# A change to a kernel

A Trainium2 kernel in raw Bass. Each change is traced through the code before it is run; then its result is given, and at the end why.

## The inputs

From the reference program:

~~~python
kernel_name = 'mk_prb_d2_jaxref_r4_4eaf77'
~~~

The reference program's inputs, by name, type and shape:

~~~text
L0_attn_x: float32 [8, 512, 256]
L0_attn_W_qkv: float32 [256, 768]
L0_attn_b_qkv: float32 [768]
L0_ffn_centroids: float32 [8, 256]
L0_ffn_ln_g: float32 [8, 256]
L0_ffn_ln_b: float32 [8, 256]
L0_ffn_w1: float32 [8, 1024, 256]
L0_ffn_b1: float32 [8, 1024]
L0_ffn_w2: float32 [8, 256, 1024]
L0_ffn_b2: float32 [8, 256]
L1_attn_Wqkv_w: float32 [768, 256]
L1_attn_Wqkv_b: float32 [768]
L1_attn_conv_w: float32 [256, 256, 3]
L1_attn_conv_b: float32 [256]
L1_attn_out_w: float32 [256, 256]
L1_attn_out_b: float32 [256]
L1_ffn_U1: float32 [256, 64]
L1_ffn_V1: float32 [64, 1024]
L1_ffn_b1: float32 [1024]
L1_ffn_U2: float32 [1024, 64]
L1_ffn_V2: float32 [64, 256]
L1_ffn_b2: float32 [256]
~~~

## The kernel

This version passes the check below. Parts that the changes do not touch are left out, as marked.

~~~python
import concourse.bass as bass
from concourse import mybir
from contextlib import ExitStack
F32 = mybir.dt.float32
BF = mybir.dt.bfloat16
I32 = mybir.dt.int32
U32 = mybir.dt.uint32
ALU = mybir.AluOpType
ACT = mybir.ActivationFunctionType
AX = mybir.AxisListType
NB = 8
NT = 32
NE = 8
TM = 39
EPS = 1e-5
NEG = -(2.0 ** 127)
DOWN = dict(base=0, pattern=[[-1, 128]], channel_multiplier=1)
QP, KP = (0, 0, 0, 1, 1, 2), (0, 1, 2, 0, 1, 0)
class Waits:
    def __init__(self, engine):
        self.engine = engine
        self.passed = {}
    def wait_ge(self, sem, value):
        if value > self.passed.get(sem.name, 0):
            self.passed[sem.name] = value
            self.engine.wait_ge(sem, value)
class Unit:
    def __init__(self, n, kind, b, c):
        self.n, self.kind, self.b, self.c = n, kind, b, c
        self.causal = kind > 0
        self.buf = n % 3
        self.fill = n // 3 + 1
def layer1_order():
    order, a1, a2 = [], 0, 0
    while a2 < NB:
        if a1 < NB and a1 < a2 + 2:
            order += [(1, a1, 0), (1, a1, 1)]
            a1 += 1
        else:
            order += [(2, a2, 0), (2, a2, 1)]
            a2 += 1
    return order
UNITS0 = [Unit(n, 0, n // 2, n % 2) for n in range(16)]
UNITS1 = [Unit(n, kind, b, c) for n, (kind, b, c) in enumerate(layer1_order(), 16)]
NUM = {(u.kind, u.b, u.c): u.n for u in UNITS0 + UNITS1}
QK = {}
for _u in UNITS0 + UNITS1:
    for _z in ((0, 1) if _u.kind < 2 else (0,)):
        QK[_u.n, _z] = len(QK) + 1
VN = {}
for _u in UNITS0 + UNITS1:
    if _u.kind < 2:
        VN[_u.kind, _u.b, _u.c] = len(VN) + 1
BEFORE_K = {}
_last = None
for _u in UNITS0 + UNITS1:
    if _u.kind < 2:
        BEFORE_K[_u.n], _last = _last, _u
def packs_of(u):
    if u.causal:
        return [(0, (0, 1, 2, 3)), (1, (0, 1)), (1, (2, 3))] + [(qb, (j,)) for j in range(4) for qb in (2, 3)]
    return [(qb, (j,)) for j in range(4) for qb in range(4)]
def s1_uses(u):
    return 2 * (len(packs_of(u)) + 1)
S1_BASE = {}
_n = 0
for _u in UNITS0 + UNITS1:
    S1_BASE[_u.n] = _n
    _n += s1_uses(_u)
LAYER1 = S1_BASE[16]
GROUPS = ((0,), (1, 2, 3), (4, 5, 6, 7))
GROUP = {_b: _i for _i, _g in enumerate(GROUPS) for _b in _g}
def s1_bank(k):
    return k % 2 if k < LAYER1 else (k - LAYER1 + 1) % 3
def exps_of(u, kb):
    return (4, 4, 2, 1)[kb] if u.causal else 4
def exps_before(u, g, kb):
    before = 512 + 22 * (u.n - 16) if u.causal else 32 * u.n
    return before + sum(exps_of(u, k % 4) for k in range(4 * g + kb))
TOPS = {}
_n = 0
for _u in UNITS0:
    for _g in range(2):
        TOPS[_u.n, _g] = _n + len(packs_of(_u))
        _n += len(packs_of(_u)) + 1
for _u in UNITS1:
    for _g in range(2):
        _n += len(packs_of(_u))
        TOPS[_u.n, _g] = _n + 2 * (_u.n - 16) + _g
def bank_of(u, z):
    return 2 if u.n < 18 else (0, 1, 0)[z]
def interleave(lanes):
    live = [True] * len(lanes)
    k = 0
    while any(live):
        for z, (g, every) in enumerate(lanes):
            if live[z] and k % every == 0:
                try:
                    next(g)
                except StopIteration:
                    live[z] = False
        k += 1
def none():
    return iter(())
def steps(n):
    for _ in range(n):
        yield
def weave(e, *lanes):
    if e.counts is None:
        COUNTS.append([sum(1 for _ in g) + 1 for g in lanes])
        return
    counts = e.counts.pop(0)
    order = sorted(((i + 0.5) / n, z) for z, n in enumerate(counts) for i in range(n))
    for _, z in order:
        next(lanes[z], None)
def take(lane, n):
    for _ in range(n):
        if next(lane, 0) == 0:
            return
        yield
def chain(*lanes):
    for lane in lanes:
        yield from lane
def layer0(e):
    u = UNITS0
    weave(e, chain(e.norms(0), e.project_unit(u[0]), e.project_unit(u[1]), e.affinities(0), steps(20)),
          chain(steps(24), e.norms(1), e.affinities(1)), e.bias2())
    e.attention_init()
    weave(e, e.maxp(u[0]), chain(e.norms(2), e.affinities(2)), chain(e.twices(0), e.twices(1), e.twices(2)))
    first, second = e.experts(0), e.experts(1)
    for i in range(16):
        lanes = [e.expp(u[i])]
        if i < 15:
            lanes.append(e.maxp(u[i + 1]))
        if i < 14:
            lanes.append(e.pre0(u[i + 2]))
        if i < NB:
            lanes.append(e.base(i))
        if i == 0:
            lanes += [chain(e.route(), e.scatter()), e.weights(0)]
        if 1 <= i < 8:
            lanes.append(take(first, 34 if i < 7 else 60))
        if i == 8:
            lanes.append(e.weights(1))
        if 9 <= i < 15:
            lanes.append(take(second, 34 if i < 14 else 60))
        weave(e, *lanes)
    e.layer0_end()
def ffn(e):
    e.ffn_begin()
    interleave([(e.gathers(0), 1)])
    interleave([(e.gathers(1), 1), (e.joined(0), 1)])
    e.ffn_parts()
    for b in range(-1, NB - 2):
        lanes = [(e.far(b), 1)] if b >= 0 else []
        if b >= 1:
            lanes.append((e.tail(b - 1), 1))
        lanes.append((e.near(b + 1), 2))
        if b < 1:
            lanes.append((e.gathers(b + 3), 1))
        for z in {-1: (1,), 0: (2, 3)}.get(b, (b + 3,)):
            if z < NB:
                lanes.append((e.joined(z), 1))
        if 0 <= b and b + 4 < NB:
            lanes.append((e.gathers(b + 4), 1))
        if b >= 0:
            lanes.append((e.ones_rows(b), 4))
        if b == NB - 3:
            lanes.append((e.pre1(UNITS1[0]), 1))
        interleave(lanes)
    interleave([(e.far(NB - 2), 1), (e.tail(NB - 3), 1), (e.near(NB - 1), 2), (e.pre1(UNITS1[1]), 1)])
    e.causal_masks()
    interleave([(e.far(NB - 1), 1), (e.tail(NB - 2), 1)])
    last = e.tail(NB - 1)
# ... lines 175 to 186 left out
class Memory:
    def __init__(self, nc, ctx):
# ... lines 189 to 209 left out
        self.MB = [ps("Ma"), ps("Mb"), self.S1[2]]
# ... lines 211 to 229 left out
        self.cT = NM[:, 2048:3076].rearrange("p (c n) -> p c n", c=2)
# ... lines 231 to 248 left out
        self.xTd = nc.dram_tensor("xTd", (NB, 128, 2, 512), F32).ap()
# ... lines 250 to 324 left out
class Signals:
    def __init__(self, nc, ctx):
# ... lines 327 to 331 left out
        self.d_x = [sem(f"d_x{b}") for b in range(NB)]
# ... lines 333 to 381 left out
        self.ct_mm, self.ct_done = sem("ct_mm"), sem("ct_done")
# ... lines 383 to 385 left out
class Engine:
# ... lines 387 to 449 left out
    def base(self, b):
# ... lines 451 to 453 left out
        yield from steps(16)
    def add_norm(self, b, k): pass
    def pre0(self, u):
# ... lines 457 to 459 left out
        yield from self.project_unit(u)
        yield from steps(9)
# ... lines 462 to 473 left out
    def bias2(self):
        return steps(3)
    def route(self):
        self.route_bank = self.bank()
        yield from self.routing()
    def routing(self):
        return steps(46)
    def scatter(self):
        return steps(32)
    def experts(self, p):
        self.experts_begin(p)
        self.fetch(p, 0)
        self.fetch(p, 1)
        yield
        yield from self.lead(p, 0)
        yield from self.rise(p, 0)
        yield from self.lead(p, 1)
        if p == 0:
            self.fetch(p, 2)
        for t in range(TM):
            ahead = t + 3 - p
            if ahead < TM:
                self.fetch(p, ahead)
            self.turn(p, t, self.bank())
            yield
            if t + 1 < TM:
                yield from self.rise(p, t + 1)
            if t + 2 < TM:
                yield from self.lead(p, t + 2)
            i = self.bank()
            for h in range(2):
                self.down(p, t, h, i)
                yield
    def lead(self, p, t):
        if p == 0:
            self.head(t, self.bank())
            yield
    def rise(self, p, t):
        i = self.bank()
        for c in range(2):
            self.up(p, t, c, i)
            yield
    def experts_begin(self, p): pass
    def fetch(self, p, t): pass
    def head(self, t, i): pass
    def up(self, p, t, c, i): pass
    def turn(self, p, t, i): pass
    def down(self, p, t, h, i): pass
    def maxp(self, u):
        return self.maxima(u) if u.causal else self.maxp0(u)
    def maxp0(self, u):
        return steps(s1_uses(u))
    def maxima(self, u):
        for g in range(2):
            for qb, js in packs_of(u):
                self.top(u, g, qb, js)
                next(self.chain, None)
                yield
            self.chain = self.shift(u, g)
        if u.n == 47:
            yield from self.chain
    def shift(self, u, g):
        yield
        yield
        self.turn_m(u, g)
        self.split_m(u, g)
        yield
        self.rows(u, g)
        yield
    def top(self, u, g, qb, js): pass
    def turn_m(self, u, g): pass
    def split_m(self, u, g): pass
    def rows(self, u, g): pass
    def gathers(self, b):
        return steps(4)
    def joined(self, b):
        return steps(18)
    def near(self, b):
        return steps(4)
    def far(self, b):
        return steps(8)
    def tail(self, b):
        return steps(4)
    def ones_rows(self, b):
# ... lines 558 to 604 stand in the diff
    def part(self, u, z, k): pass
    def high1(self, u, z): pass
    def rest(self, u, z): pass
    def fan1(self, u, z): pass
    def values(self, u): pass
    def turn_c(self, u, c): pass
    def keep_c(self, u, c): pass
    def convolve(self, u, i): pass
    def fin1(self, u):
        if u.kind != 2 or u.c != 1:
            return
        yield from steps(6)
        for c in range(2):
            self.turn_f(u, c)
            yield
            self.keep_f(u, c)
            yield
        yield from steps(4)
        for h in range(2):
            self.out(u, h)
            yield
            self.add_out(u, h)
            yield
        self.store(u)
    def turn_f(self, u, c): pass
    def keep_f(self, u, c): pass
    def out(self, u, h): pass
    def add_out(self, u, h): pass
    def store(self, u): pass
    def expp(self, u):
        if u.causal:
            yield from self.exponentials(u)
            return
        for g in range(2):
            for kb in range(4):
                for j0 in range(4):
                    self.scores(u, g, kb, j0, 1, 0)
                    if self.late is not None and j0 >= 1:
                        yield from self.finish()
                    yield
                self.late = (u, g, kb)
        if u.n == 15:
            yield from self.finish()
    def exponentials(self, u):
        for g in range(2):
            for kb in range(4):
                n0 = 128 * kb
                per = (1, 1, 2, 4)[kb]
                for j0 in range(0, 4, per):
                    self.scores(u, g, kb, j0, per, n0)
                    self.products()
                    yield
                self.due.append([2, u, g, kb])
        if u.n == 47:
            for _ in range(8):
                self.products()
                yield
    def products(self):
        for d in self.due:
            d[0] -= 1
        while self.due and self.due[0][0] == 0:
            _, u, g, kb = self.due.pop(0)
            self.product(u, g, kb)
            if kb == 3:
                self.closing = self.close1(u, g)
        next(self.closing, None)
    def close1(self, u, g):
        yield
        self.copy_o(u, g)
        yield
        yield
        self.turn_o(u, g)
        yield
        self.divide(u, g)
        yield
    def copy_o(self, u, g): pass
    def turn_o(self, u, g): pass
    def divide(self, u, g): pass
    def finish(self):
        (u, g, kb), self.late = self.late, None
        self.product(u, g, kb)
        if kb == 3:
            yield
            yield from self.close(u, g)
    def scores(self, u, g, kb, j0, per, n0): pass
    def product(self, u, g, kb): pass
    def close(self, u, g):
        return steps(1)
class TensorE(Engine):
# ... lines 694 to 697 left out
    def mbank(self, i, sem, value):
        if self.mfree[i] is not None:
            self.e.wait_ge(*self.mfree[i])
        self.mfree[i] = (sem, value)
        return self.m.MB[i]
# ... lines 703 to 707 left out
    def turn_x(self, b, c, i):
        e, m, s = self.e, self.m, self.s
        M = self.mbank(i, s.xT_done, 2 * b + c + 1)
# ... lines 711 to 713 left out
    def affinity(self, b, i):
        e, m, s = self.e, self.m, self.s
        M = self.mbank(i, s.af_done, b + 1)
# ... lines 717 to 724 left out
    def project0(self, u, z, i):
# ... lines 726 to 731 left out
        if z < 2:
            M = self.mbank(i, s.rr_done, QK[u.n, z])
            self.query_key(u, z, m.xTb, M)
        else:
            M = self.mbank(i, s.v_done, VN[0, u.b, u.c])
# ... lines 737 to 781 left out
    def s1_free(self, k):
# ... lines 783 to 786 left out
        if k == LAYER1 + 2:
            e.wait_ge(s.qs_done, NB)
# ... lines 789 to 827 left out
    def turn_o(self, u, g):
        e, m, s = self.e, self.m, self.s
        M = self.mbank(1, s.ctx_done, 2 * (u.n - 16) + g + 1)
# ... lines 831 to 834 left out
    def routing(self):
        e, m, s = self.e, self.m, self.s
        yield from steps(8)
        M = self.mbank(self.route_bank, s.counts, 1)
# ... lines 839 to 843 left out
        yield from steps(38)
# ... lines 845 to 848 left out
    def head(self, t, i):
        e, m, s = self.e, self.m, self.s
        self.regs[t] = self.raw.value_load(m.texp[0:1, t:t + 1], min_val=0, max_val=NE - 1)
        M = self.mbank(i, s.hT_done, t + 1)
# ... lines 853 to 857 left out
    def up(self, p, t, c, i):
        e, m, s = self.e, self.m, self.s
        n = p * TM + t
        if c == 0:
            if p:
                self.regs[t] = self.raw.value_load(m.texp[0:1, t:t + 1], min_val=0, max_val=NE - 1)
            self.mbank(i, s.up_done, n + 1)
# ... lines 865 to 868 left out
        z = self.nc.tensor.matmul(m.MB[i][:, :], m.hT[t % 2][:, c, :],
# ... lines 870 to 872 left out
    def turn(self, p, t, i):
        e, m, s = self.e, self.m, self.s
        n = p * TM + t
        M = self.mbank(i, s.turn_done, n + 1)
# ... lines 877 to 881 left out
    def down(self, p, t, h, i):
        e, m, s = self.e, self.m, self.s
        n = p * TM + t
        if h == 0:
            self.mbank(i, s.y_done, n + 1)
            e.wait_ge(s.turn_done, n + 1)
        M = m.MB[i]
# ... lines 889 to 903 left out
        e.wait_ge(s.y_done, 2 * TM)
        e.wait_ge(*self.mfree[2])
    def near(self, b):
        e, m, s = self.e, self.m, self.s
        for c in range(2):
            M = self.mbank(0, s.nT_done, 2 * b + c + 1)
            e.wait_ge(s.xn_done, NB + b + 1)
            self.turn4(M, m.XN[b % 2], c).then_inc(s.nT_mm, 1)
            yield
        M = self.mbank(0, s.p_res, b + 1)
        e.wait_ge(s.nT_done, 2 * b + 2)
        e.wait_ge(s.d_l1, 144)
        for cc in range(2):
            t = self.nc.tensor.matmul(M[:, :], m.U1[:, cc, :], m.XT[:, cc, 512 * b:512 * b + 512],
                                      start=(cc == 0), stop=(cc == 1))
        t.then_inc(s.p_mm, 1)
        yield
        yield
    def far(self, b):
        e, m, s = self.e, self.m, self.s
        p = m.PT[b % 2]
        e.wait_ge(s.p_lo, b + 1)
        e.wait_ge(s.p_dup, b + 1)
        e.wait_ge(s.v1_parts, 1)
        for f in range(8):
            k = 8 * b + f
            if k >= 3:
                e.wait_ge(s.gelu, k - 2)
            for z, (vv, pp) in enumerate(((m.VA, 0), (m.VA, 1), (m.VB, 2))):
                t = self.nc.tensor.matmul(m.hb[k % 3][:, :], vv[:, f * 128:(f + 1) * 128], p[:, pp, :],
                                          start=(z == 0), stop=(z == 2))
            t.then_inc(s.v1_mm, 1)
            if f % 2 == 1 and f >= 3:
                self.second(b, f - 3)
                self.second(b, f - 2)
            yield
    def second(self, b, f):
        e, m, s = self.e, self.m, self.s
        k, h = 8 * b + f, f % 2
        e.wait_ge(s.gelu, k + 1)
        if f < 2 and b >= 2:
            e.wait_ge(s.qs_done, b - 1)
        self.nc.tensor.matmul(m.qb[b % 2][64 * h:64 * h + 64, :], m.U2[:, f, :], m.HT[k % 4],
                              start=(f < 2), stop=(f >= 6), skip_group_check=True).then_inc(s.u2_mm, 1)
    def tail(self, b):
        e, m, s = self.e, self.m, self.s
        self.second(b, 6)
        self.second(b, 7)
        yield
        yield
        for h in range(2):
            M = self.mbank(1, s.y2_add, 2 * b + h + 1)
            e.wait_ge(s.qs_done, b + 1)
            for k in range(2):
                t = self.nc.tensor.matmul(
                    M[:, k * 256:(k + 1) * 256], m.QS[b % 2][:, (2 * h + k) * 128:(2 * h + k + 1) * 128], m.V2,
                    start=True, stop=True)
            t.then_inc(s.y2_mm, 1)
            yield
    def part(self, u, z, k):
        e, m, s, b = self.e, self.m, self.s, u.b
        xT = m.XT[:, :, 512 * b:512 * b + 512]
        i = bank_of(u, z)
        if k == 0:
            e.wait_ge(s.d_l2, 96)
            e.wait_ge(s.nT_done, 2 * b + 2)
            self.mbank(i, *((s.rr_done, QK[u.n, z]) if z < 2 else (s.v_done, VN[1, b, u.c])))
        M = m.MB[i]
        if z < 2:
            off = 256 * z + 128 * u.c
            t = self.nc.tensor.matmul(M[:, :], m.WQ[:, k, off:off + 128], xT[:, k, :], start=(k == 0), stop=(k == 1))
            if k == 1:
                t.then_inc(s.qk_mm, 1)
        else:
            off = 512 + 128 * u.c
            for cc in range(2):
                t = self.nc.tensor.matmul(
                    M[:, k * 128:(k + 1) * 128], xT[:, cc, k * 128:(k + 1) * 128], m.WQ[:, cc, off:off + 128],
                    start=(cc == 0), stop=(cc == 1))
            if k == 3:
# ... lines 984 to 990 stand in the diff
        e, m, s, b, c = self.e, self.m, self.s, u.b, u.c
        if i == 0:
            self.mbank(0, s.rr_done, QK[u.n, 0])
            e.wait_ge(s.ct_done, 2 * b + 2)
            e.wait_ge(s.pads, 1)
        k, cc = i // 2, i % 2
        t = self.nc.tensor.matmul(m.MB[0][:, :], m.CW[:, i, c * 128:c * 128 + 128], m.cT[:, cc, k:k + 512],
                                  start=(i == 0), stop=(i == 5))
        if i == 5:
            t.then_inc(s.qk_mm, 1)
    def layer1_init(self):
        e, s = self.e, self.s
        e.wait_ge(s.gelu, 64)
        e.wait_ge(s.qs_done, NB)
    def turn_f(self, u, c):
        e, m, s, b = self.e, self.m, self.s, u.b
        M = self.mbank(1, s.ft_done, 2 * b + c + 1)
        e.wait_ge(s.ctx_done, 2 * (u.n - 16) + 2)
        self.turn4(M, m.CTX[2], c).then_inc(s.ft_mm, 1)
    def out(self, u, h):
        e, m, s, b = self.e, self.m, self.s, u.b
        M = self.mbank(0, s.out_add, 2 * b + h + 1)
        e.wait_ge(s.ft_done, 2 * b + 2)
        for k in range(2):
            for cc in range(2):
                t = self.nc.tensor.matmul(
                    M[:, k * 256:(k + 1) * 256], m.c2T[:, cc, (2 * h + k) * 128:(2 * h + k + 1) * 128],
                    m.OW[:, cc, :], start=(cc == 0), stop=(cc == 1))
        t.then_inc(s.out_mm, 1)
class VectorE(Engine):
    def begin(self):
        nc, e, m, s = self.nc, self.e, self.m, self.s
        self.own = 0
        self.s1 = 0
        self.rstds = 0
        nc.vector.memset(m.bt, 0.0).then_inc(s.b_zero, 1)
        for ka in m.KA:
            nc.vector.memset(ka[96:99, :, :], 1.0)
        for t in m.V0:
            nc.vector.memset(t[:, :, :, 16:17], 1.0)
        nc.vector.memset(m.PV[:, :], 0.0).then_inc(s.att_ready, 1)
    def mark(self, instruction):
        instruction.then_inc(self.s.v_own, 1)
        self.own += 1
        return self.own
    def moments(self, t):
        m = self.m
        a = self.mark(self.nc.vector.bn_stats(m.sts[:, t, :], m.X[:, t, :]))
        self.e.wait_ge(self.s.v_own, a)
        return self.mark(self.nc.vector.bn_aggr(m.mv[:, t, :], m.sts[:, t, :]))
    def stats(self, b, k):
        self.e.wait_ge(self.s.d_x[b], 16)
        self.last = self.moments(4 * b + k)
    def seed0(self, i, j):
        nc, e, m, s, mark = self.nc, self.e, self.m, self.s, self.mark
        lo, hi = 4 * GROUPS[i][0], 4 * GROUPS[i][-1] + 4
        nu, w, y = m.nu[:, lo:hi], m.nt[:, lo:hi], (m.rs, m.rs2)[j][:, lo:hi]
        if j == 0:
            e.wait_ge(s.v_own, self.last)
            a = mark(nc.vector.tensor_scalar(nu, m.mv[:, lo:hi, 1], EPS, None, ALU.add))
            e.wait_ge(s.v_own, a)
        else:
            e.wait_ge(s.nu0, i + 1)
        a = mark(nc.vector.tensor_scalar(w.bitcast(I32), nu.bitcast(I32), 1, None, ALU.arith_shift_right))
        e.wait_ge(s.v_own, a)
        nc.vector.tensor_scalar(y.bitcast(I32), w.bitcast(I32), -1.0, 1597463007.0,
                                ALU.mult, ALU.add).then_inc(s.seed0[j], 1)
    def normal(self, b, k):
        e, m, s, t = self.e, self.m, self.s, 4 * b + k
        e.wait_ge(s.rstd0[0], GROUP[b] + 1)
        if b >= 2:
            e.wait_ge(s.xT_mm, 2 * b - 2)
        x = self.nc.vector.tensor_scalar(m.xn[b % 2][:, k, :], m.X[:, t, :], m.mv[:, t, 0:1], m.rs[:, t:t + 1],
                                         ALU.subtract, ALU.mult)
        if k == 3:
            x.then_inc(s.xn_done, 1)
    def affinity(self, b, i):
        m, s = self.m, self.s
        self.e.wait_ge(s.af_mm, b + 1)
        self.nc.vector.tensor_copy(m.AF[:, 4 * b:4 * b + 4, :],
                                   m.MB[i][:, 0:32].rearrange("p (k e) -> p k e", k=4)).then_inc(s.af_done, 1)
    def seed(self, var, y, lo, hi, after):
# ... lines 1073 to 1086 left out
        yield from steps(3)
        return n
    def norm(self, b, xn):
# ... lines 1090 to 1094 left out
        n = yield from self.seed(m.mv[:, 4 * b:4 * b + 4, 1], m.rs[:, 4 * b:4 * b + 4], 4 * b, 4 * b + 4, a)
# ... lines 1096 to 1110 left out
    def project0(self, u, z, i):
        m = self.m
        if z < 2:
            self.residue(u, z, m.MB[i], m.BQK[:, 2 * z + u.c:2 * z + u.c + 1])
        else:
            self.value(u, m.MB[i])
# ... lines 1117 to 1153 left out
        M = m.S1[s1_bank(k)]
# ... lines 1155 to 1183 left out
    def divide(self, u, g):
        nc, e, m, s = self.nc, self.e, self.m, self.s
        i = 2 * (u.n - 16) + g
        mo = m.MB[1][:, :].rearrange("p (k j d) -> p k j d", k=4, j=4)
# ... lines 1188 to 1217 left out
    def routing(self):
# ... lines 1219 to 1227 left out
        e.wait_ge(s.af_done, NB)
        e.wait_ge(s.xT_mm, 2 * NB)
        e.wait_ge(s.d_h0, 16 * NB)
# ... lines 1231 to 1254 left out
        a1 = mark(v.tensor_copy(flat(m.wi), m.MB[self.route_bank][:, 0:256]))
        v.tensor_copy(flat(m.tot), m.MB[self.route_bank][:, 256:512]).then_inc(s.counts, 1)
# ... lines 1257 to 1350 left out
    def head(self, t, i):
# ... lines 1352 to 1358 left out
        for c in range(2):
            y = nc.vector.tensor_scalar(
                m.hT[t % 2][:, c, :], m.MB[i][:, c * 128:(c + 1) * 128],
                m.GB[:, bass.ds(r, 1), c:c + 1], m.GB[:, bass.ds(r, 1), 2 + c:3 + c], ALU.mult, ALU.add)
        y.then_inc(s.hT_done, 1)
    def joined(self, b):
# ... lines 1365 to 1379 left out
        yield from self.norm(b, m.XN[b % 2])
    def ffn_parts(self):
# ... lines 1382 to 1401 left out
        v.memset(m.cT[:, :, 0:1], 0.0)
        v.memset(m.cT[:, :, 513:514], 0.0).then_inc(s.pads, 1)
    def near(self, b):
# ... lines 1405 to 1411 left out
        nc.vector.tensor_tensor(m.Pr, m.MB[0][:, :], p[:, 0, :], ALU.subtract).then_inc(s.p_res, 1)
# ... lines 1413 to 1420 left out
    def tail(self, b):
# ... lines 1422 to 1424 left out
        for h in range(2):
            tg = m.X[:, 4 * b + 2 * h:4 * b + 2 * h + 2, :]
            e.wait_ge(s.y2_mm, 2 * b + h + 1)
            e.wait_ge(s.xn_done, NB + b + 1)
            nc.vector.tensor_tensor(tg, tg, m.MB[1][:, :].rearrange("p (k n) -> p k n", k=2),
# ... lines 1430 to 1438 left out
    def layer1_init(self):
        nc, e, m, s = self.nc, self.e, self.m, self.s
        e.wait_ge(s.y2_mm, 2 * NB)
        e.wait_ge(s.qs_done, NB)
        nc.vector.memset(m.KA[0][96:99, :, :], 1.0)
        nc.vector.memset(m.PV[:, :], 0.0).then_inc(s.att_ready, 1)
    def rest(self, u, z):
        m, c = self.m, u.c
        if u.kind == 1:
            self.residue(u, z, m.MB[bank_of(u, z)], m.BQK[:, 2 * z + c:2 * z + c + 1])
        else:
            self.residue(u, z, m.MB[0], m.CB[:, c:c + 1])
    def values(self, u):
        self.value(u, self.m.MB[bank_of(u, 2)])
    def add_out(self, u, h):
# ... lines 1454 to 1457 left out
        nc.vector.tensor_tensor(tg, tg, m.MB[0][:, :].rearrange("p (k n) -> p k n", k=2),
                                ALU.add).then_inc(s.out_add, 1)
class ScalarE(Engine):
    def begin(self):
        self.s2 = 0
    def turn_x(self, b, c, i):
# ... lines 1464 to 1471 left out
        self.nc.scalar.copy(m.xTb[:, c, :], m.MB[i][:, :]).then_inc(s.xT_done, 1)
# ... lines 1473 to 1494 left out
    def project0(self, u, z, i):
        m = self.m
        if z < 2:
            self.high(u, z, m.MB[i], m.BQK[:, 2 * z + u.c:2 * z + u.c + 1])
# ... lines 1499 to 1512 left out
        before = BEFORE_K[u.n] if z else (UNITS0 + UNITS1)[u.n - 1] if u.n else None
# ... lines 1514 to 1519 left out
    def scores(self, u, g, kb, j0, per, n0):
# ... lines 1521 to 1527 left out
        elif u.causal:
            e.wait_ge(s.x2_base, NB)
            e.wait_ge(s.p_mm, NB)
# ... lines 1531 to 1536 left out
    def copy_o(self, u, g):
# ... lines 1538 to 1541 left out
        nc.scalar.copy(m.O[:, :], m.PV[:, :]).then_inc(s.pv_read, 1)
    def routing(self):
# ... lines 1544 to 1547 left out
        yield from steps(45)
    def experts_begin(self, p):
        e, s = self.e, self.s
        e.wait_ge(s.tex, 1)
        e.wait_ge(s.d_h0, 16 * NB)
        e.wait_ge(s.d_b1, 16)
        if p == 0:
            self.regs = {}
    def up(self, p, t, c, i):
        e, m, s, n = self.e, self.m, self.s, p * TM + t
        if c == 0:
            return
        self.regs[t] = self.raw.value_load(m.texp[0:1, t:t + 1], min_val=0, max_val=NE - 1)
        e.wait_ge(s.up_mm, n + 1)
        if n >= 2:
            e.wait_ge(s.turn_mm, n - 1)
        self.nc.scalar.copy(m.AA[n % 2], m.MB[i][:, :]).then_inc(s.up_done, 1)
    def turn(self, p, t, i):
        e, m, s, n = self.e, self.m, self.s, p * TM + t
        e.wait_ge(s.turn_mm, n + 1)
        if n:
            e.wait_ge(s.y_mm, n)
        for k in range(4):
            x = self.nc.scalar.activation(
                m.AT[:, k, :], m.MB[i][:, k * 128:(k + 1) * 128], ACT.Relu,
                bias=m.B1T[:, bass.ds(self.regs[t], 1), 4 * p + k:4 * p + k + 1])
        x.then_inc(s.turn_done, 1)
    def down(self, p, t, h, i):
        e, m, s, n = self.e, self.m, self.s, p * TM + t
        if h == 0:
            return
        e.wait_ge(s.y_mm, n + 1)
        if n >= 2:
            sems, before = (s.d_y, n - 2) if n - 2 < TM else (s.d_ya, n - 2 - TM)
            e.wait_ge(sems[before % 2], 16 * (before // 2 + 1))
        self.nc.scalar.copy(m.Y[n % 2], m.MB[i][:, 0:256]).then_inc(s.y_done, 1)
    def ffn_begin(self):
        self.e.wait_ge(self.s.pv_mm, 128)
    def near(self, b):
        nc, e, m, s = self.nc, self.e, self.m, self.s
        p = m.PT[b % 2]
        for c in range(2):
            e.wait_ge(s.nT_mm, 2 * b + c + 1)
            nc.scalar.copy(m.XT[:, c, 512 * b:512 * b + 512], m.MB[0][:, :]).then_inc(s.nT_done, 1)
            yield
        e.wait_ge(s.p_mm, b + 1)
        if b >= 2:
            e.wait_ge(s.v1_mm, 8 * b - 8)
        nc.scalar.copy(p[:, 0, :], m.MB[0][:, :]).then_inc(s.p_hi, 1)
        yield
        yield
        e.wait_ge(s.p_hi, b + 1)
        nc.scalar.copy(p[64:128, 2, :], p[64:128, 0, :]).then_inc(s.p_dup, 1)
    def far(self, b):
        nc, e, m, s = self.nc, self.e, self.m, self.s
        for f in range(8):
            k = 8 * b + f
            e.wait_ge(s.v1_mm, k + 1)
            if k >= 4:
                e.wait_ge(s.u2_mm, k - 3)
            nc.scalar.activation(m.HT[k % 4], m.hb[k % 3][:, :], ACT.Gelu_apprx_tanh,
                                 bias=m.FBI[:, f:f + 1]).then_inc(s.gelu, 1)
            yield
    def tail(self, b):
        e, m, s = self.e, self.m, self.s
        e.wait_ge(s.u2_mm, 8 * b + 8)
        if b >= 2:
            e.wait_ge(s.y2_mm, 2 * b - 2)
        self.nc.scalar.copy(m.QS[b % 2], m.qb[b % 2][:, :]).then_inc(s.qs_done, 1)
        yield from steps(4)
    def high1(self, u, z):
        m, c = self.m, u.c
        self.e.wait_ge(self.s.d_l2, 96)
        if u.kind == 1:
            self.high(u, z, m.MB[bank_of(u, z)], m.BQK[:, 2 * z + c:2 * z + c + 1])
        else:
            self.high(u, z, m.MB[0], m.CB[:, c:c + 1])
    def keep_c(self, u, c):
        e, m, s, b = self.e, self.m, self.s, u.b
        e.wait_ge(s.ct_mm, 2 * b + c + 1)
# ... lines 1628 to 1634 stand in the diff
        if b:
            e.wait_ge(s.out_mm, 2 * b)
        self.nc.scalar.copy(m.c2T[:, c, :], m.MB[1][:, :]).then_inc(s.ft_done, 1)
class GpSimdE(Engine):
    def begin(self):
        g, e, m, s = self.nc.gpsimd, self.e, self.m, self.s
        self.own = 0
        self.rstds = 0
        self.idle = set()
        g.memset(m.ident[:, :], 0.0).then_inc(s.consts, 1)
        e.wait_ge(s.consts, 1)
        g.affine_select(out=m.ident[:, :], in_=m.ident[:, :], compare_op=ALU.not_equal, fill=1.0,
                        **DOWN).then_inc(s.consts, 1)
        for t, pattern, cm in ((m.io8, [[1, NE]], 0), (m.ioT, [[1, TM]], 0), (m.tok, [[128, NT]], 1)):
            g.iota(t[:, :], pattern=pattern, base=0, channel_multiplier=cm,
                   allow_small_or_imprecise_dtypes=True).then_inc(s.consts, 1)
        g.memset(m.z39[:, :], 0).then_inc(s.consts, 1)
        g.iota(m.pid[:, :], pattern=[[0, 1]], base=0, channel_multiplier=1,
               allow_small_or_imprecise_dtypes=True).then_inc(s.consts, 1)
    def mark(self, instruction):
        instruction.then_inc(self.s.g_own, 1)
        self.own += 1
        return self.own
    def iterate(self, y, nu, w, w2):
        g, e, s = self.nc.gpsimd, self.e, self.s
        for i in range(3):
            a = self.mark(g.tensor_tensor(w, y, y, ALU.mult))
            e.wait_ge(s.g_own, a)
            a = self.mark(g.tensor_tensor(w2, w, nu, ALU.mult))
            e.wait_ge(s.g_own, a)
            a = self.mark(g.tensor_scalar(w, w2, -0.5, 1.5, ALU.mult, ALU.add))
            e.wait_ge(s.g_own, a)
            x = g.tensor_tensor(y, y, w, ALU.mult)
            if i < 2:
                e.wait_ge(s.g_own, self.mark(x))
            yield x
    def newton(self, y, lo, hi):
        e, m, s = self.e, self.m, self.s
        yield from steps(3)
        self.rstds += 1
        e.wait_ge(s.seed, self.rstds)
        for i, x in enumerate(self.iterate(y, m.nu[:, lo:hi], m.nt[:, lo:hi], m.nw[:, lo:hi])):
            if i == 2:
                x.then_inc(s.rstd, 1)
            yield
    def newton0(self, i, j):
        g, e, m, s = self.nc.gpsimd, self.e, self.m, self.s
        lo, hi = 4 * GROUPS[i][0], 4 * GROUPS[i][-1] + 4
        nu, w, w2, rs, rs2 = m.nu[:, lo:hi], m.nt[:, lo:hi], m.nw[:, lo:hi], m.rs[:, lo:hi], m.rs2[:, lo:hi]
        e.wait_ge(s.seed0[j], i + 1)
        for x in self.iterate((rs, rs2)[j], nu, w, w2):
            pass
        if j == 0:
            x.then_inc(s.rstd0[0], 1)
            e.wait_ge(s.rstd0[0], i + 1)
            self.mark(g.tensor_scalar(m.rsb[:, lo:hi], rs, 1.0, None, ALU.add))
            a = self.mark(g.tensor_tensor(w, m.mv[:, lo:hi, 0], rs, ALU.mult))
            b = self.mark(g.tensor_tensor(w2, rs, rs, ALU.mult))
            e.wait_ge(s.g_own, a)
            self.mark(g.tensor_scalar(m.bsb[:, lo:hi], w, -1.0, None, ALU.mult))
            e.wait_ge(s.g_own, b)
            a = self.mark(g.tensor_tensor(w2, w2, m.mv[:, lo:hi, 1], ALU.mult))
            e.wait_ge(s.g_own, a)
            g.tensor_scalar(nu, w2, EPS, None, ALU.add).then_inc(s.nu0, 1)
        else:
            e.wait_ge(s.g_own, self.mark(x))
            self.mark(g.tensor_tensor(m.rsa[:, lo:hi], rs, rs2, ALU.mult))
            g.tensor_tensor(m.bsa[:, lo:hi], m.bsb[:, lo:hi], rs2, ALU.mult).then_inc(s.rstd0[1], 1)
    def project0(self, u, z, i):
        if z < 2:
            self.low(u, z)
    def low(self, u, z):
        g, e, m, s = self.nc.gpsimd, self.e, self.m, self.s
        i = QK[u.n, z]
        e.wait_ge(s.rr_done, i)
        g.tensor_copy(m.spl[:, z, 1, :], m.rr[:, :]).then_inc(s.mid_done, 1)
        e.wait_ge(s.mid_done, i)
        g.tensor_tensor(m.spl[:, z, 2, :], m.rr[:, :], m.spl[:, z, 1, :], ALU.subtract).then_inc(s.lo_done, 1)
    def close(self, u, g):
        yield
# ... lines 1715 to 1720 left out
    def routing(self):
        g, e, m, s = self.nc.gpsimd, self.e, self.m, self.s
        e.wait_ge(s.d_h0, 16 * NB)
# ... lines 1724 to 1727 left out
        yield from steps(46)
# ... lines 1729 to 1775 left out
    def causal_masks(self):
        g, e, m, s = self.nc.gpsimd, self.e, self.m, self.s
        e.wait_ge(s.nT_mm, 2 * NB - 2)
# ... lines 1779 to 1786 left out
    def joined(self, b):
        yield from steps(8)
        yield from self.newton(self.m.rs[:, 4 * b:4 * b + 4], 4 * b, 4 * b + 4)
        yield from steps(4)
    def tail(self, b):
        e, m, s = self.e, self.m, self.s
        yield from steps(4)
# ... lines 1794 to 1798 left out
    def rest(self, u, z):
        self.low(u, z)
class SyncE(Engine):
    def begin(self):
# ... lines 1803 to 1808 left out
        for b in range(1, NB):
# ... lines 1810 to 1822 left out
    def load_x(self, b):
        e, m, s = self.e, self.m, self.s
        e.wait_ge(s.d_xT, 16 * (NB - 1))
        e.wait_ge(s.af_mm, NB)
# ... lines 1827 to 1831 left out
    def fan(self, u, z):
# ... lines 1833 to 1846 left out
        for j, part in enumerate(of):
            self.start(to[16 * j:16 * j + 16, :, :], part, s.d_f[z][u.buf])
        if u.kind == 1 and z == 1:
            self.start(m.ks[2 * u.b + u.c], m.spl[:, 1, :, :], s.d_ks)
    def maxp0(self, u):
        for g in range(2):
            yield from steps(len(packs_of(u)))
# ... lines 1854 to 1862 left out
    def scatter(self):
        e, m, s = self.e, self.m, self.s
        yield from steps(32)
# ... lines 1866 to 1896 left out
    def fan1(self, u, z):
        self.fan(u, z)
# ... lines 1899 to 1902 left out
    def end(self):
        self.e.wait_ge(self.s.d_out, 16 * NB)
# ... lines 1905 to 1933 left out
def kernel(**inputs):
    import numpy as np
    import concourse.bacc as bacc
    from concourse.bass_utils import run_bass_kernel_spmd
# ... lines 1938 to 1979 left out
~~~

## The check

Each version is built for the chip and then run in the instruction-level simulator with its race detector on. The run must end, and the outputs must be finite and agree with the reference within bounds. A version can fail by a data race, a semaphore race, a deadlock, NaN or inf, wrong values, a read of memory that it has not written, or a refusal by the build. The simulator fills memory that was never written with NaN and refuses most reads of bytes that still belong to an earlier tile.

## Change 1, to the kernel above

~~~diff
--- before.py
+++ after.py
@@ -558,47 +558,50 @@
         return steps(2 if b < 4 else 0)
     def pre1(self, u):
         if u.kind == 1:
+            self.part(u, 0, 0)
+            yield
+            self.part(u, 0, 1)
+            yield
+            self.high1(u, 0)
+            self.part(u, 1, 0)
+            yield
+            self.rest(u, 0)
+            self.part(u, 1, 1)
+            yield
+            self.high1(u, 1)
+            yield
+            self.rest(u, 1)
+            self.fan1(u, 0)
+            yield
+            yield
+            self.fan1(u, 1)
             yield from steps(3)
-            self.part(u, 0, 0)
-            yield
-            self.part(u, 0, 1)
-            yield
-            self.high1(u, 0)
-            yield
-            self.rest(u, 0)
-            self.part(u, 1, 0)
-            yield
-            self.part(u, 1, 1)
-            yield
-            self.fan1(u, 0)
-            self.high1(u, 1)
-            yield
-            self.rest(u, 1)
-            yield
             for k in range(4):
                 self.part(u, 2, k)
-                if k == 1:
-                    self.fan1(u, 1)
+                yield
                 yield
             self.values(u)
             return
-        soon = u.c or u.b not in (0, NB - 1)
-        yield from steps(3 if u.c else 1 if soon else 6)
         if u.c == 0:
-            for c in range(2):
-                self.turn_c(u, c)
-                yield
-                self.keep_c(u, c)
-                yield
+            if u.b in (0, NB - 1):
+                yield from steps(6)
+            self.turn_c(u, 0)
+            yield
+            self.keep_c(u, 0)
+            self.turn_c(u, 1)
+            yield
+            self.keep_c(u, 1)
+            yield
         for i in range(6):
             self.convolve(u, i)
-            if i == 3:
+            if i == 4:
                 self.fan1(u, 1)
-            if soon or i % 2:
+            if u.c or i % 2:
                 yield
         self.high1(u, 0)
         yield
         self.rest(u, 0)
+        yield
         yield
         self.fan1(u, 0)
         yield
@@ -984,7 +987,7 @@
                 t.then_inc(s.v_mm, 1)
     def turn_c(self, u, c):
         e, m, s, b = self.e, self.m, self.s, u.b
-        M = self.mbank(0, s.ct_done, 2 * b + c + 1)
+        M = self.mbank(c, s.ct_done, 2 * b + c + 1)
         e.wait_ge(s.ctx_done, 2 * (NUM[1, b, 1] - 16) + 2)
         self.turn4(M, m.CTX[b % 2], c).then_inc(s.ct_mm, 1)
     def convolve(self, u, i):
@@ -1628,7 +1631,7 @@
         e.wait_ge(s.pads, 1)
         if b:
             e.wait_ge(s.qk_mm, QK[NUM[2, b - 1, 1], 0])
-        self.nc.scalar.copy(m.cT[:, c, 1:513], m.MB[0][:, :]).then_inc(s.ct_done, 1)
+        self.nc.scalar.copy(m.cT[:, c, 1:513], m.MB[c][:, :]).then_inc(s.ct_done, 1)
     def keep_f(self, u, c):
         e, m, s, b = self.e, self.m, self.s, u.b
         e.wait_ge(s.ft_mm, 2 * b + c + 1)
~~~

### Trace

1. The diff, hunk by hunk.
- `pre1`, kind 1: the leading `steps(3)` goes. `part(u,1,0)` now comes before `rest(u,0)`, and `part(u,1,1)` still before `high1(u,1)`. The fans move, three empty steps follow `fan1(u,1)`, and each value part takes two yields. It touches `MB[bank_of(u,z)]`, `rr_done`, `qk_mm`, `v_done` and `spl`.
- `pre1`, kind 2: `turn_c`/`keep_c` are overlapped, the leading delays change, `fan1(u,1)` moves to i == 4, and one yield is added after `rest`.
- `turn_c`: bank 0 becomes bank c, with semaphore `ct_done`.
- `keep_c`: reads `MB[c]`.

2. `turn_c`/`keep_c` data. TensorE writes `MB[c]` and raises `ct_mm`; ScalarE's `keep_c` waits `ct_mm >= 2b+c+1` and copies `MB[c]`. The release recorded for that bank is `(ct_done, 2b+c+1)`. For b=0 the values are 1 and 2, for b=3 7 and 8, for b=7 15 and 16. The copy into `cT` has the same shape as before, and a ScalarE read of PSUM is legal. `convolve` at i == 0 still has `e.wait_ge(s.ct_done, 2 * b + 2)`. No race is found here.

3. What `mbank` demands. It waits on the release left by the bank's last user, then records the new one. That orders accesses, but TensorE blocks if the release comes later in the common issue order. Every engine walks the same generators, so a wait is harmless if it names an earlier event. A wait naming a later event is safe only if the releasing engine can get there without anything that TensorE issues after that wait. The question is which waits now point forward.

4. Units 16 and 17: `bank_of` gives 2 for all z when `u.n < 18`. `part(u,1,0)` records `rr_done, QK[u,1]` on bank 2 but first waits `(rr_done, QK[u,0])`, which VectorE's `rest(u,0)` raises. Before, `rest(u,0)` preceded `part(u,1,0)`; now it is one step later. For unit 16 the interleave has lanes far(5), tail(4), near(6), ones_rows, pre1. Round 2 runs `part(1,0)` on TensorE and round 3 runs `rest(0)`. In round 3 TensorE would issue tail's h=1 matmul (`y2_mm` 10), behind the blocked part. If VectorE's tail reaches h=1 in round 3, it waits `y2_mm >= 10` ahead of `rest(0)`, which closes a cycle. VectorE's yields before its loop are in omitted lines 1422-1424, so this stays a possibility.

5. Positions in layer 1. The layer 1 calls (lines 175-186) are omitted. `layer0` pairs `expp(i)`, `maxp(i+1)`, `pre0(i+2)`, and `chain`/`closing` state fits the same pairing, which is taken as likely. A causal expp has 2*(4+4+2+1)=22 yields, count 23. maxp has 2*11=22, count 23. If layer 1 weaves its lanes as `layer0` does, lane step i sits at (i+0.5)/n.

6. Where `turn_o` falls. Group 1's kb=3 entry is appended on the 23rd call. In the next unit, step 0 brings it to 1 and step 1 to 0, and `product` and the first `close1` step run. Step 2 is `copy_o`, step 3 is empty, step 4 is `turn_o`, step 5 is `divide`. The positions are 4.5/23=0.196 and 5.5/23=0.239. For group 0 the append is on entry to step 11, product at 12, `turn_o` at 15 (0.674), `divide` at 16 (0.717).

7. Kind 1, old code, count 15: `part(u,1,0)` at 6.5/15=0.433 and `rest(u,1)` at 9.5/15=0.633. Bank 1 was taken and released between 0.239 and 0.674, so it missed both `turn_o` windows. That agreement supports the assumed pairing.

8. Kind 1, new code. Yields: part00 (step 0), part01 (1), high0+part10 (2), rest0+part11 (3), high1(1) (4), rest1+fan0 (5), then an empty step, fan1(1) and its delay, and eight value yields: 18 in all, count 19. `part(u,1,0)` is at 2.5/19=0.132 and `rest(u,1)` at 5.5/19=0.289. `turn_o` at 0.196 now falls inside the interval.

9. Running unit 19 during unit 17's exponentials, with n >= 18 so bank 1. At 0.132 TensorE sets `mfree[1] = (rr_done, QK[19,1])`. At 0.184 it issues `part(19,1,1)`. At 0.196 `M = self.mbank(1, s.ctx_done, 2 * (u.n - 16) + g + 1)` for unit 16, g=1 waits `rr_done >= QK[19,1]`. VectorE raises that only in `rest(19,1)` at 0.289. Can VectorE reach it? Its maxp lane has its own `top` at 0.196, after expp in the tie order, and another at 0.239. Each maximum needs a score matmul that TensorE issues after the blocked `turn_o`. VectorE's `divide` at 0.239 also needs `turn_o`'s result, since its `mo` is `m.MB[1]`. VectorE's queue is strict FIFO, as the Trainium skill's PSUM page says, so `rest(19,1)` cannot overtake `divide`. TensorE waits on VectorE and VectorE on TensorE: a cycle.

10. Does some wait order let VectorE escape? `divide` alone closes the cycle, whatever `top` does. A hidden layer-1 lane order that delayed pre1 could avoid it, but no hunk changes one.

11. Kind 2 with c=0, middle b: 10 yields, count 11. `turn_c(1)` is at 1.5/11=0.136, `keep_c(1)` at 2.5/11=0.227. On these assumed positions `turn_o` at 0.196 waits `ct_done`, again forward. ScalarE's exponential of step 4 was fed before `turn_o`, and its next is at 0.239, after `keep_c(1)`, so this one gets through. For b=7, `steps(6)` gives count 17; `turn_c(0)` at 0.382 follows the `divide` at 0.239 that its `ctx_done` wait needs.

12. Fans: `fan1(u,0)` still follows `rest(u,0)`, and in kind 1 `fan1(u,1)` follows `rest(u,1)`. Nothing is read before it is produced.

13. Weighing. The bank change itself is well guarded. The kind 1 reordering holds bank 1 across `turn_o` while its release lies behind `divide` in VectorE's order, and units 16/17 carry a second possible cycle on bank 2, met earlier if real. Both end in the same kind of stop. The remaining doubt is the omitted layer-1 lane order. The forecast is a deadlock.

Verdict before the run: it deadlocks (chance of passing: 17 in 100).

### Result

The version deadlocked.

~~~text
DeadlockException: Deadlock detected!
simulate(): machine quiescent with 54 timeline(s) still parked — deadlock:
  core 0 I-19002: parked on SemWait { wait: SyncWait { sync_type: semaphore, id: 224, ant_name: Some("y2_mm"), wait_mode: sem_ge_imm, wait_value: Some(10), wait_reg: None }, receive_overhead_ns: 7 }
  core 0 I-26953: parked on SemWait { wait: SyncWait { sync_type: semaphore, id: 220, ant_name: Some("v1_mm"), wait_mode: sem_ge_imm, wait_value: Some(44), wait_reg: None }, receive_overhead_ns: 8 }
  core 0 I-30021: parked on SemWait { wait: SyncWait { sync_type: semaphore, id: 139, ant_name: Some("rr_done"), wait_mode: sem_ge_imm, wait_value: Some(33), wait_reg: None }, receive_overhead_ns: 35 }
[cut]
~~~

## Trying a fix

Step 4 found it: VectorE's `tail(4)` waits `y2_mm` 10, and TensorE's `part(16, 1, 0)` waits `rr_done` 33, `QK[16, 0]`, on bank 2. ScalarE's `v1_mm` 44 wait belongs to `far(5)`, k = 43. Step 9's bank 1 cycle needs its own cure. The message is cut.

~~~diff
--- before.py
+++ after.py
@@ -559,4 +559,5 @@
     def pre1(self, u):
         if u.kind == 1:
+            yield from steps(3)
             self.part(u, 0, 0)
             yield
@@ -564,7 +565,11 @@
             yield
             self.high1(u, 0)
-            self.part(u, 1, 0)
+            if u.n >= 18:
+                self.part(u, 1, 0)
             yield
             self.rest(u, 0)
+            if u.n < 18:
+                self.part(u, 1, 0)
+                yield
             self.part(u, 1, 1)
             yield
@@ -576,5 +581,4 @@
             yield
             self.fan1(u, 1)
-            yield from steps(3)
             for k in range(4):
                 self.part(u, 2, k)
~~~

Units 16 and 17 again take bank 2 for `part(u, 1, 0)` only after `rest(u, 0)` is issued. With the three empty steps moved to the front, later units still count 19 and likely hold bank 1 from 5.5/19 = 0.289 to 8.5/19 = 0.447, between the two `turn_o` windows. If layer 1 weaves as `layer0` does, the kind 2 wait of step 11 still points forward, though ScalarE should reach its release. The left-out layer-1 lanes and buffer waits are the remaining risk. Chance of passing: 80 in 100.

The patched version passed the check.

The pass confirms that the reported order is cured, with the early `part(u, 1, 0)` kept from unit 18 on; the patched version was not run on a chip. It gives up that overlap for units 16 and 17, and the early start of every kind 1 unit. The move of `steps(3)` rests on the left-out layer-1 lanes, and no run tested it alone. That move also puts an unguarded `part(16, 1, 0)` in round 5, after the h=1 matmul of `tail(4)` in round 3, so it may remove the reported order without the split at `u.n < 18`. The pass does not show that both edits are needed. "Step 9's bank 1 cycle needs its own cure" is therefore not proven.

## Why change 1 failed

The deciding rule comes from the code: a bank's wait must not name a release that sits behind work the waiting engine still owes. Before the change, `rest(u, 0)` stood ahead of `part(u, 1, 0)` in the same step, so TensorE had already issued all that VectorE needed to reach the release. A chip would hang too, since these waits block in-order queues.

The trace in hindsight. Step 4 derived the reported cycle, with the right semaphore value and rounds, but called it "a possibility" because VectorE's yields in `tail` are left out. The parked wait settles that. The verdict rested mainly on steps 9 and 10, a bank 1 cycle across `turn_o`, which depends on the left-out layer-1 lanes. The failing run stopped before it, and the patched version, by the same assumed weave, moves bank 1's use away from both windows, so neither run shows whether that cycle is real.

To carry over. When a matmul that reuses a PSUM bank is moved ahead of the step that frees the bank, list what the same engine issues between the two steps, and check whether the freeing engine waits on any of it first, separately for units that share one bank.
